# A change to a kernel

A Trainium2 kernel in Tile for eight cores. Each change is traced through the code before it is run; then its result is given, and at the end why.

## The inputs

From the reference program:

~~~python
kernel_name = 'mk_seq_postln_d1_jaxref_r4_6c9aba'
~~~

The reference program's inputs, by name, type and shape, before any split over the cores:

~~~text
L0_attn_x: bfloat16 [1, 4096, 256]
L0_attn_Wq: bfloat16 [256, 256]
L0_attn_bq: bfloat16 [256]
L0_attn_Wk: bfloat16 [256, 64]
L0_attn_bk: bfloat16 [64]
L0_attn_Wv: bfloat16 [256, 64]
L0_attn_bv: bfloat16 [64]
L0_attn_Wo: bfloat16 [256, 256]
L0_attn_bo: bfloat16 [256]
L0_ffn_W_r: bfloat16 [256, 256]
L0_ffn_W_k: bfloat16 [256, 256]
L0_ffn_W_v: bfloat16 [256, 256]
L0_ffn_mu_r: bfloat16 [256]
L0_ffn_mu_k: bfloat16 [256]
~~~

## The kernel

This version passes the check below.

~~~python
from concourse import bass, mybir
from concourse.libnrt import PhysicalAddress, get_dma_mask_from_physical, logical_to_physical_core_id
from concourse.masks import make_identity
BF = mybir.dt.bfloat16
F32 = mybir.dt.float32
ACT = mybir.ActivationFunctionType
ALU = mybir.AluOpType
ENG = mybir.EngineType
NEG = -1.0e30
def input_shard_spec():
    return {}
def kernel(tc, ins, outs):
    nc = tc.nc
    x = ins["L0_attn_x"]
    out = outs[0]
    groups = [list(range(8))]
    with (
        tc.sbuf_pool(name="const", bufs=1) as cp,
        tc.sbuf_pool(name="work", bufs=2) as wp,
        tc.psum_pool(name="ps_s", bufs=2) as ps_s,
        tc.psum_pool(name="ps_a", bufs=2) as ps_a,
        tc.psum_pool(name="ps_t", bufs=1) as ps_t,
        tc.psum_pool(name="ps_o", bufs=1) as ps_o,
    ):
        junk = cp.tile([128, 512], BF, name="junk")
        nc.vector.memset(junk[:], 0.0)
        brow = cp.tile([128, 704], BF, name="brow")
        nc.vector.memset(brow[:], 0.0)
        pid = nc.sync.partition_id()
        x_sb = cp.tile([128, 5, 256], BF, name="x_sb")
        wq = cp.tile([128, 2, 256], BF, name="wq")
        wk = cp.tile([128, 2, 64], BF, name="wk")
        wv = cp.tile([128, 2, 64], BF, name="wv")
        wo = cp.tile([128, 2, 256], BF, name="wo")
        wr = cp.tile([128, 2, 256], BF, name="wr")
        wkf = cp.tile([128, 2, 256], BF, name="wkf")
        wvf = cp.tile([128, 2, 256], BF, name="wvf")
        vm = cp.tile([16, 128], BF, name="vm")
        dummy = cp.tile([128, 1], F32, name="dummy")
        def kxn(ap):
            return ap.rearrange("(o p) n -> p o n", p=128)
        def xrows(start, n):
            return x[0, bass.ds(start, n), :].rearrange("(t p) c -> p t c", p=128)
        nc.vector.memset(vm[:], 0.0)
        nc.scalar.dma_start(wk[:], kxn(ins["L0_attn_Wk"][:, :]))
        nc.scalar.dma_start(wq[:], kxn(ins["L0_attn_Wq"][:, :]))
        nc.scalar.activation(dummy[:], junk[:, 0:1], ACT.Exp)
        braw = cp.tile([1, 320], BF, name="braw")
        nc.gpsimd.dma_start(braw[:, 0:256], ins["L0_attn_bq"][:].unsqueeze(0))
        nc.gpsimd.dma_start(braw[:, 256:320], ins["L0_attn_bk"][:].unsqueeze(0))
        nc.sync.dma_start(x_sb[:, 1:3, :], xrows(pid * 512, 256))
        nc.sync.dma_start(x_sb[:, 0:1, :], xrows((pid * 512 + 3968) % 4096, 128))
        nc.sync.dma_start(x_sb[:, 3:5, :], xrows(pid * 512 + 256, 256))
        nc.sync.dma_start(wv[:], kxn(ins["L0_attn_Wv"][:, :]))
        nc.sync.dma_start(brow[0:1, 384:448], ins["L0_attn_bv"][:].unsqueeze(0))
        nc.sync.dma_start(wr[:], kxn(ins["L0_ffn_W_r"][:, :]))
        nc.sync.dma_start(vm[0:2, :], ins["L0_ffn_mu_r"][:].rearrange("(o p) -> o p", p=128))
        nc.sync.dma_start(vm[2:4, :], ins["L0_ffn_mu_k"][:].rearrange("(o p) -> o p", p=128))
        nc.sync.dma_start(wo[:], kxn(ins["L0_attn_Wo"][:, :]))
        nc.sync.dma_start(brow[0:1, 448:704], ins["L0_attn_bo"][:].unsqueeze(0))
        nc.sync.dma_start(wkf[:], kxn(ins["L0_ffn_W_k"][:, :]))
        nc.sync.dma_start(wvf[:], kxn(ins["L0_ffn_W_v"][:, :]))
        ident = cp.tile([128, 128], BF, name="ident")
        make_identity(nc, ident[:])
        row0 = cp.tile([128, 512], BF, name="row0")
        nc.gpsimd.memset(row0[:], 0.0)
        nc.gpsimd.memset(row0[0:1, :], 1.0)
        gm = cp.tile([128, 4], F32, name="gm")
        nc.gpsimd.memset(gm[:], 1.0)
        for hf in range(2):
            sl = gm[64 * hf : 64 * hf + 64, :]
            nc.gpsimd.affine_select(out=sl, in_=sl, compare_op=ALU.is_ge, fill=0.0,
                                    base=0, pattern=[[-16, 4]], channel_multiplier=1)
            nc.gpsimd.affine_select(out=sl, in_=sl, compare_op=ALU.is_ge, fill=0.0,
                                    base=15, pattern=[[16, 4]], channel_multiplier=-1)
        mm = cp.tile([128, 64], BF, name="mm")
        mx = cp.tile([128, 64], BF, name="mx")
        lm = cp.tile([128, 2, 128], BF, name="lm")
        lx = cp.tile([128, 2, 128], BF, name="lx")
        nc.gpsimd.memset(mm[:], 0.0)
        nc.gpsimd.memset(mx[:], 0.0)
        nc.gpsimd.memset(lm[:], 0.0)
        for hf in range(2):
            rows = slice(64 * hf, 64 * hf + 64)
            nc.gpsimd.affine_select(out=mm[rows, :], in_=mm[rows, :], compare_op=ALU.is_ge, fill=NEG,
                                    base=0, pattern=[[1, 64]], channel_multiplier=-1)
            nc.gpsimd.affine_select(out=mx[rows, :], in_=mx[rows, :], compare_op=ALU.is_gt, fill=NEG,
                                    base=0, pattern=[[-1, 64]], channel_multiplier=1)
            nc.gpsimd.memset(mm[64 * hf : 64 * hf + 1, :], NEG)
            for k in range(2):
                idr = ident[rows, 64 * hf : 64 * hf + 64]
                nc.vector.tensor_copy(lm[rows, k, 64:128], idr)
                nc.vector.tensor_copy(lx[rows, k, 0:64], idr)
                nc.vector.tensor_copy(lx[rows, k, 64:128], idr)
                nc.vector.memset(lm[64 * hf : 64 * hf + 1, k, 64:128], 0.0)
        tbl = cp.tile([128, 2, 8], F32, name="tbl")
        nc.gpsimd.memset(tbl[:], 0.0)
        nc.gpsimd.memset(tbl[:, 0, 0:1], 1.0)
        nc.gpsimd.memset(tbl[:, 1, 1:8], 1.0)
        ppid = nc.gpsimd.partition_id()
        core = cp.tile([128, 2], F32, name="core")
        nc.gpsimd.tensor_copy(core[:], tbl[:, :, bass.ds(ppid, 1)].rearrange("p a b -> p (a b)"))
        for hf in range(2):
            row = slice(64 * hf, 64 * hf + 1)
            nc.gpsimd.tensor_scalar(lm[row, 1, 0:64], lm[row, 1, 0:64], core[row, 0:1], None, op0=ALU.add)
            nc.gpsimd.tensor_scalar(lx[row, 1, :], lx[row, 1, :], core[row, 0:1], None, op0=ALU.max)
        nhalf = cp.tile([128, 1], F32, name="nhalf")
        nc.gpsimd.memset(nhalf[:], -0.5)
        nc.vector.tensor_copy(brow[0:1, 256:384].rearrange("a (g e d) -> a g e d", g=4, e=2),
                              braw[:, 256:320].rearrange("a (g d) -> a g d", g=4).unsqueeze(2).to_broadcast([1, 4, 2, 16]))
        nc.vector.tensor_copy(brow[0:1, 0:256].rearrange("a (j g r) -> a g j r", j=2, g=4),
                              braw[:, 0:256].rearrange("a (g j r) -> a g j r", g=4, j=2))
        wk2 = cp.tile([128, 2, 4, 2, 16], BF, name="wk2")
        for e in range(2):
            nc.vector.tensor_copy(wk2[:, :, :, e, :], wk[:].rearrange("p o (g d) -> p o g d", g=4))
        wq2 = cp.tile([128, 2, 2, 4, 32], BF, name="wq2")
        for o in range(2):
            nc.vector.tensor_copy(wq2[:, o].rearrange("p j g r -> p g j r"),
                                  wq[:, o, :].rearrange("p (g j r) -> p g j r", g=4, j=2))
        xT = cp.tile([128, 2, 640], BF, name="xT")
        kr = cp.tile([128, 640], BF, name="kr")
        k4 = cp.tile([128, 4, 640], BF, name="k4")
        qT = cp.tile([128, 2, 514], BF, name="qT")
        vv = cp.tile([128, 9, 4, 17], BF, name="vv")
        nc.gpsimd.memset(vv[:, :, :, 16:17], 1.0)
        starts = [0, 128, 256, 384, 512, 64, 192, 320, 448]
        muc = cp.tile([128, 8], F32, name="muc")
        o_sb = cp.tile([128, 5, 256], BF, name="o_sb")
        rl = cp.tile([128, 5, 16], F32, name="rl")
        zT = cp.tile([128, 2, 514], BF, name="zT")
        z_sb = cp.tile([128, 5, 256], BF, name="z_sb")
        mine = cp.tile([128, 4, 256], BF, name="mine")
        every = cp.tile([128, 7, 4, 256], BF, name="every")
        outv = out[0].rearrange("(r t p) f -> t p r f", r=8, t=4)
        def warm(n):
            s = ps_s.tile([128, 1024], F32, name="s", tag="s")
            for i in range(n):
                nc.tensor.matmul(s[:, 0:512], lhsT=junk[:, 0:128], rhs=junk[:], start=True, stop=True)
        def columns(dst, src, n):
            pc = ps_a.tile([128, 16], BF, name="pc", tag="a")
            nc.tensor.transpose(pc[:], src[:], ident[0:16, 0:16])
            nc.vector.tensor_copy(dst, pc[:, 0:n])
        def xt(t, eng):
            pt = ps_t.tile([128, 2, 128], BF, name="pt", tag="t")
            for o in range(2):
                nc.tensor.transpose(pt[:, o, :], x_sb[:, t, 128 * o : 128 * o + 128], ident[:])
            dst = xT[:, :, 128 * t : 128 * t + 128]
            if eng == "v":
                nc.vector.tensor_copy(dst, pt[:])
            else:
                nc.scalar.copy(dst, pt[:])
        def kproj(t0, t1):
            c0, c1 = 128 * t0, 128 * t1
            pk = ps_a.tile([128, 512], F32, name="pk", tag="a")
            for o in range(2):
                nc.tensor.matmul(pk[:, 0 : c1 - c0], lhsT=wk2[:, o].rearrange("p g e d -> p (g e d)"),
                                 rhs=xT[:, o, c0:c1], start=(o == 0), stop=False)
            nc.tensor.matmul(pk[:, 0 : c1 - c0], lhsT=brow[:, 256:384], rhs=row0[:, 0 : c1 - c0], start=False, stop=True)
            nc.scalar.copy(kr[:, c0:c1], pk[:, 0 : c1 - c0])
            for i in range(4):
                nc.vector.tensor_scalar(k4[:, i, c0:c1], kr[:, c0:c1], gm[:, i : i + 1], None, op0=ALU.mult)
        def qproj(t0, t1, jj):
            c1 = 128 * t1
            q0 = max(128 * t0, 127)
            n = c1 - q0
            pq = ps_a.tile([128, 512], F32, name="pq", tag="a")
            for o in range(2):
                nc.tensor.matmul(pq[:, 0:n], lhsT=wq2[:, o, jj].rearrange("p g r -> p (g r)"),
                                 rhs=xT[:, o, q0:c1], start=(o == 0), stop=False)
            nc.tensor.matmul(pq[:, 0:n], lhsT=brow[:, 128 * jj : 128 * jj + 128], rhs=row0[:, 0:n], start=False, stop=True)
            skip = 128 - q0 if q0 < 128 else 0
            nc.vector.tensor_copy(qT[:, jj, q0 + skip - 128 : c1 - 128], pq[:, skip:n])
            if skip:
                nc.vector.tensor_copy(qT[:, jj, 512:513], pq[:, 0:1])
        def vproj(w0, w1):
            pv = ps_a.tile([128, 5, 64], F32, name="pv", tag="a")
            for w in range(w0, w1):
                for o in range(2):
                    nc.tensor.matmul(pv[:, w - w0, :], lhsT=xT[:, o, starts[w] : starts[w] + 128], rhs=wv[:, o, :],
                                     start=(w == w0 and o == 0), stop=False, skip_group_check=True)
            n = w1 - w0
            nc.tensor.matmul(pv[:, 0:n, :], lhsT=row0[:, 0:128], rhs=brow[:, 384:448].unsqueeze(1).to_broadcast([128, n, 64]),
                             start=False, stop=True, skip_group_check=True)
            nc.vector.tensor_copy(vv[:, w0:w1, :, 0:16], pv[:, 0:n, :].rearrange("p w (g d) -> p w g d", g=4))
        def head(v, jj):
            return 4 * (v // 2) + 2 * jj + v % 2
        probs = {}
        def scores(p, kind, fill=0):
            s = ps_s.tile([128, 1024], F32, name="s", tag="s")
            if kind == 2:
                l, m = lx[:, 1 if p == 0 else 0, :], mx
            else:
                l, m = lm[:, 1 if p + kind == 0 else 0, :], mm
            for _ in range(fill + 1):
                for hf in range(2):
                    rows = slice(64 * hf, 64 * hf + 64)
                    nc.tensor.matmul(s[:, 512 * hf : 512 * hf + 512], lhsT=l[rows],
                                     rhs=m[rows, :].unsqueeze(1).to_broadcast([64, 8, 64]),
                                     start=True, stop=False, skip_group_check=True)
            for i in range(4):
                for hf in range(2):
                    rows = slice(64 * hf, 64 * hf + 64)
                    c = 512 * hf + 128 * i
                    for par in range(2) if kind == 2 else (kind,):
                        b = 2 * p + par
                        if kind == 2:
                            dst, k0, n = s[64 * par : 64 * par + 64, c : c + 128], 64 * b, 64
                        else:
                            dst, k0, n = s[:, c : c + 128], 64 + 64 * b, 128
                        nc.tensor.matmul(dst, lhsT=k4[rows, i, k0 : k0 + n], rhs=qT[rows, :, 64 * b : 64 * b + 64],
                                         start=False, stop=(i == 3), skip_group_check=True)
            pr = wp.tile([128, 1024], BF, name=f"p{kind}", tag=f"p{kind}")
            nc.scalar.activation(pr[:], s[:], ACT.Exp, scale=0.25)
            probs[p, kind] = pr
        def values_main(p):
            po = ps_o.tile([128, 16, 17], F32, name="po", tag="o")
            probs[p, "o"] = po
            for v in range(8):
                for jj in range(2):
                    c = 128 * v + 64 * jj
                    for par in range(2):
                        win = (5 + p) if par == 0 else p + 1
                        nc.tensor.matmul(po[64 * par : 64 * par + 64, head(v, jj), :], lhsT=probs[p, par][:, c : c + 64],
                                         rhs=vv[:, win, v // 2, :], start=(v == 0 and jj == 0), stop=False,
                                         skip_group_check=True)
        def values_extra(p):
            po = probs[p, "o"]
            for v in range(8):
                for jj in range(2):
                    c = 128 * v + 64 * jj
                    for par in range(2):
                        q = slice(64 * par, 64 * par + 64)
                        nc.tensor.matmul(po[q, head(v, jj), :], lhsT=probs[p, 2][q, c : c + 64], rhs=vv[q, p, v // 2, :],
                                         start=False, stop=(v == 7 and jj == 1), skip_group_check=True)
            normalize(p + 1, po, 128)
        def normalize(t, po, n):
            nc.vector.reciprocal(rl[0:n, t, :], po[0:n, :, 16])
            nc.vector.tensor_tensor(
                o_sb[0:n, t, :].rearrange("p (h d) -> p h d", h=16), po[0:n, :, 0:16],
                rl[0:n, t, :].unsqueeze(2).to_broadcast([n, 16, 16]), op=ALU.mult)
        def scores_halo():
            s = ps_s.tile([128, 2, 512], F32, name="s", tag="s")
            for i in range(4):
                for hf in range(2):
                    rows = slice(64 * hf, 64 * hf + 64)
                    nc.tensor.matmul(s[:, hf, 2 * i : 2 * i + 2], lhsT=k4[rows, i, 0:128], rhs=qT[rows, :, 512:513],
                                     start=(i == 0), stop=(i == 3), skip_group_check=True)
            ph = wp.tile([128, 2, 8], BF, name="ph", tag="ph")
            nc.scalar.activation(ph[:], s[:, :, 0:8], ACT.Exp, scale=0.25)
            probs["halo"] = ph
        def values_halo():
            ph = probs["halo"]
            po = ps_o.tile([128, 16, 17], F32, name="po", tag="o")
            for v in range(8):
                for jj in range(2):
                    c = 2 * (v % 4) + jj
                    nc.tensor.matmul(po[0:1, head(v, jj), :], lhsT=ph[:, v // 4, c : c + 1],
                                     rhs=vv[:, 0, v // 2, :], start=(v == 0 and jj == 0), stop=(v == 7 and jj == 1),
                                     skip_group_check=True)
            normalize(0, po, 1)
        def layernorm(dst, src, n):
            st = wp.tile([128, 6], F32, name="st", tag="st")
            mv = wp.tile([128, 2], F32, name="mv", tag="mv")
            ve = wp.tile([128, 2], F32, name="ve", tag="ve")
            nc.vector.bn_stats(st[0:n, :], src)
            nc.vector.bn_aggr(mv[0:n, :], st[0:n, :])
            nc.vector.tensor_scalar(ve[0:n, 0:1], mv[0:n, 1:2], 1e-5, None, op0=ALU.add)
            nc.gpsimd.tensor_tensor(ve[0:n, 1:2], ve[0:n, 0:1], nhalf[0:n, :], op=ALU.pow)
            return lambda: nc.vector.tensor_scalar(dst, src, mv[0:n, 0:1], ve[0:n, 1:2], op0=ALU.subtract, op1=ALU.mult)
        pend = {}
        def rows_of(t):
            return 1 if t == 0 else 128
        def o_transpose(t):
            n = rows_of(t)
            pt = ps_t.tile([128, 2, 128], BF, name="pot", tag="t")
            for o in range(2):
                nc.tensor.transpose(pt[:, o, 0:n], o_sb[0:n, t, 128 * o : 128 * o + 128], ident[0:n, 0:n])
            oT = wp.tile([128, 2, 128], BF, name="oT", tag="oT")
            nc.scalar.copy(oT[:, :, 0:n], pt[:, :, 0:n])
            pend["oT", t] = oT
        def project_out(t):
            n, oT = rows_of(t), pend["oT", t]
            y = ps_a.tile([128, 256], F32, name="y", tag="a")
            xs = slice(127, 128) if t == 0 else slice(0, 128)
            nc.tensor.matmul(y[0:n, :], lhsT=ident[:, xs], rhs=x_sb[:, t, :], start=True, stop=False)
            nc.tensor.matmul(y[0:n, :], lhsT=row0[:, 0:n], rhs=brow[:, 448:704], start=False, stop=False)
            for o in range(2):
                nc.tensor.matmul(y[0:n, :], lhsT=oT[:, o, 0:n], rhs=wo[:, o, :], start=False, stop=(o == 1))
            pend["z", t] = layernorm(z_sb[0:n, t, :], y[0:n, :], n)
        def z_apply(t):
            pend["z", t]()
        def z_transpose(t):
            n = rows_of(t)
            pz = ps_t.tile([128, 2, 128], BF, name="pz", tag="t")
            for o in range(2):
                nc.tensor.transpose(pz[:, o, 0:n], z_sb[0:n, t, 128 * o : 128 * o + 128], ident[0:n, 0:n])
            if t == 0:
                nc.vector.tensor_scalar(zT[:, :, 0:1], pz[:, :, 0:1], core[:, 1:2], None, op0=ALU.mult)
            else:
                nc.vector.tensor_copy(zT[:, :, 128 * t - 127 : 128 * t + 1], pz[:])
        wT = {}
        def ffn_weight(name):
            w = {"r": wr, "k": wkf, "v": wvf}[name]
            pw = ps_a.tile([128, 2, 256], BF, name="pw", tag="a")
            for co in range(2):
                for do in range(2):
                    nc.tensor.transpose(pw[:, co, 128 * do : 128 * do + 128],
                                        w[:, do, 128 * co : 128 * co + 128], ident[:])
            wt = cp.tile([128, 2, 256], BF, name=f"w{name}T")
            if name == "v":
                nc.vector.tensor_scalar(wt[:], pw[:], 0.5, None, op0=ALU.mult)
                wT["v"] = wt
                return
            nc.vector.tensor_copy(wt[:], pw[:])
            i = 0 if name == "r" else 2
            for s in range(2):
                ws = cp.tile([128, 2, 256], BF, name=f"w{name}T{s}")
                for co in range(2):
                    c = 4 * s + i + co
                    nc.vector.tensor_scalar(ws[:, co, :], wt[:, co, :], muc[:, c : c + 1], None, op0=ALU.mult)
                wT[name, s] = ws
        def zs(t, s, o):
            c = 128 * t - 127 - s
            return zT[:, o, c : c + 128]
        def ffn_k(t):
            pk = ps_t.tile([128, 2, 128], F32, name="pkf", tag="t")
            for m in range(2):
                for s in range(2):
                    for o in range(2):
                        nc.tensor.matmul(pk[:, m, :], lhsT=wT["k", s][:, o, 128 * m : 128 * m + 128], rhs=zs(t, s, o),
                                         start=(m == 0 and s == 0 and o == 0), stop=(m == 1 and s == 1 and o == 1),
                                         skip_group_check=True)
            kl = wp.tile([128, 2, 128], BF, name="kl", tag="kl")
            nc.scalar.activation(kl[:], pk[:], ACT.Relu)
            ka = wp.tile([128, 2, 128], BF, name="ka", tag="ka")
            nc.vector.tensor_tensor(ka[:], kl[:], kl[:], op=ALU.mult)
            pend["ka", t] = ka
        def ffn_r(t):
            pr = ps_a.tile([128, 256], F32, name="pr", tag="a")
            for s in range(2):
                for o in range(2):
                    nc.tensor.matmul(pr[:], lhsT=zs(t, s, o), rhs=wT["r", s][:, o, :],
                                     start=(s == 0 and o == 0), stop=(s == 1 and o == 1))
            th = wp.tile([128, 256], F32, name="th", tag="th")
            nc.scalar.activation(th[:], pr[:], ACT.Tanh, scale=0.5)
            pend["th", t] = th
        def ffn_v(t):
            ka = pend["ka", t]
            pv = ps_a.tile([128, 256], F32, name="pvf", tag="a")
            for m in range(2):
                nc.tensor.matmul(pv[:], lhsT=ka[:, m, :], rhs=wT["v"][:, m, :], start=(m == 0), stop=(m == 1))
            gt = wp.tile([128, 256], F32, name="gt", tag="gt")
            nc.vector.scalar_tensor_tensor(gt[:], pend["th", t][:], 1.0, pv[:], op0=ALU.add, op1=ALU.mult)
            u = wp.tile([128, 256], F32, name="u", tag="u")
            nc.vector.tensor_tensor(u[:], gt[:], z_sb[:, t, :], op=ALU.add)
            pend["out", t] = layernorm(mine[:, t - 1, :], u[:], 128)
        def out_apply(t):
            pend["out", t]()
        def send(cc, t):
            for arm in tc.SwitchCoreId([ENG.Pool, ENG.SP], n=256):
                rank = arm.logical % 8
                if rank:
                    dst = logical_to_physical_core_id(arm.logical - rank, arm.node_id_4, trn_type="TRN2")
                    pa = PhysicalAddress.from_phys(dst, node_id=arm.node_id_4)
                    cc.remote_dma(every[:, rank - 1, t, :], mine[:, t, :], remote_sem=cc.sems[t], pid=pa.pnc,
                                  routing_id=pa.rid, dma_engine_mask=get_dma_mask_from_physical(arm.pa.phys, dst))
                else:
                    if t == 0:
                        cc.wait_entry_barrier(synchronizes=[every[:]])
                    inc = 0
                    for r in range(1, 8):
                        src = logical_to_physical_core_id(arm.logical + r, arm.node_id_4, trn_type="TRN2")
                        inc += bin(get_dma_mask_from_physical(src, arm.pa.phys)).count("1")
                    cc.wait_inc(cc.sems[t], inc, acquire=[every[:, :, t, :]])
                    nc.sync.dma_start(outv[t][:, 0, :], mine[:, t, :])
                    nc.sync.dma_start(outv[t][:, 1:8, :], every[:, :, t, :])
        with (
            tc.collective(replica_groups=groups, shared_outs=[every[:]], sems=4) as cc,
            tc.manual_schedule(engines={ENG.PE, ENG.Activation, ENG.DVE, ENG.Pool}),
        ):
            warm(7)
            xt(1, "v")
            warm(1)
            xt(0, "s")
            kproj(0, 2)
            qproj(0, 2, 0)
            qproj(0, 2, 1)
            scores(0, 0, fill=2)
            vproj(0, 2)
            xt(2, "v")
            vproj(5, 6)
            scores(0, 1, fill=1)
            xt(3, "s")
            xt(4, "v")
            scores(0, 2)
            kproj(2, 5)
            values_main(0)
            qproj(2, 5, 0)
            qproj(2, 5, 1)
            values_extra(0)
            scores(1, 0)
            vproj(2, 5)
            vproj(6, 9)
            scores_halo()
            o_transpose(1)
            scores(1, 1)
            columns(muc[:, 0:4], vm, 4)
            nc.vector.tensor_scalar(muc[:, 4:8], muc[:, 0:4], -1.0, 1.0, op0=ALU.mult, op1=ALU.add)
            project_out(1)
            values_halo()
            scores(1, 2)
            values_main(1)
            o_transpose(0)
            z_apply(1)
            values_extra(1)
            ffn_weight("k")
            project_out(0)
            scores(2, 0)
            z_transpose(1)
            o_transpose(2)
            scores(2, 1)
            z_apply(0)
            ffn_weight("r")
            project_out(2)
            scores(2, 2)
            z_transpose(0)
            values_main(2)
            ffn_weight("v")
            z_apply(2)
            values_extra(2)
            scores(3, 0)
            ffn_k(1)
            ffn_r(1)
            z_transpose(2)
            o_transpose(3)
            scores(3, 1)
            ffn_v(1)
            project_out(3)
            scores(3, 2)
            ffn_k(2)
            ffn_r(2)
            values_main(3)
            z_apply(3)
            out_apply(1)
            values_extra(3)
            ffn_v(2)
            send(cc, 0)
            z_transpose(3)
            o_transpose(4)
            ffn_k(3)
            out_apply(2)
            project_out(4)
            ffn_r(3)
            send(cc, 1)
            ffn_v(3)
            z_apply(4)
            z_transpose(4)
            ffn_k(4)
            out_apply(3)
            ffn_r(4)
            send(cc, 2)
            ffn_v(4)
            out_apply(4)
            send(cc, 3)
~~~

## The check

Each version is built for the chip and then run in the instruction-level simulator with its race detector on. The run must end, and the outputs must be finite and agree with the reference within bounds. A version can fail by a data race, a semaphore race, a deadlock, NaN or inf, wrong values, a read of memory that it has not written, or a refusal by the build. The simulator fills memory that was never written with NaN and refuses most reads of bytes that still belong to an earlier tile. Tile gives a tile its slot at its first write; tiles of one tag take their slots in the order in which the code first writes them, while other ready work may be reordered; a deadlock over slots is found when the kernel is built. The race detector takes semaphore waits and drains, with what follows from them, as order. Queue order serves between TensorE's matmuls and transposes, except in the row-tile case below; on another engine it does not order a compute instruction's write after an earlier compute instruction's read, whatever the distance. It also counts as data races, when nothing orders them, two engines on one PSUM bank and 32-partition quadrant, reads included; two matmuls from different row tiles of one tiling mode into one bank and quadrant; and two Pool instructions in which different Q7 cores both read or both write the same 16 partitions, the cores being counted from each operand's start partition. A wait on an engine's compute instruction covers its earlier compute instructions. Most reads of SBUF or PSUM bytes last written under another tensor's name are refused, padding included.

## Change 1, to the kernel above

~~~diff
--- before.py
+++ after.py
@@ -6,7 +6,7 @@
 ACT = mybir.ActivationFunctionType
 ALU = mybir.AluOpType
 ENG = mybir.EngineType
-NEG = -1.0e30
+NEG = -(2.0**100)
 def input_shard_spec():
     return {}
 def kernel(tc, ins, outs):
@@ -21,12 +21,10 @@
         tc.psum_pool(name="ps_a", bufs=2) as ps_a,
         tc.psum_pool(name="ps_t", bufs=1) as ps_t,
         tc.psum_pool(name="ps_o", bufs=1) as ps_o,
+        tc.manual_schedule(engines={ENG.PE, ENG.Activation, ENG.DVE, ENG.Pool}),
     ):
-        junk = cp.tile([128, 512], BF, name="junk")
-        nc.vector.memset(junk[:], 0.0)
+        braw = cp.tile([1, 320], BF, name="braw")
         brow = cp.tile([128, 704], BF, name="brow")
-        nc.vector.memset(brow[:], 0.0)
-        pid = nc.sync.partition_id()
         x_sb = cp.tile([128, 5, 256], BF, name="x_sb")
         wq = cp.tile([128, 2, 256], BF, name="wq")
         wk = cp.tile([128, 2, 64], BF, name="wk")
@@ -36,93 +34,25 @@
         wkf = cp.tile([128, 2, 256], BF, name="wkf")
         wvf = cp.tile([128, 2, 256], BF, name="wvf")
         vm = cp.tile([16, 128], BF, name="vm")
+        junk = cp.tile([128, 128], BF, name="junk")
         dummy = cp.tile([128, 1], F32, name="dummy")
-        def kxn(ap):
-            return ap.rearrange("(o p) n -> p o n", p=128)
-        def xrows(start, n):
-            return x[0, bass.ds(start, n), :].rearrange("(t p) c -> p t c", p=128)
-        nc.vector.memset(vm[:], 0.0)
-        nc.scalar.dma_start(wk[:], kxn(ins["L0_attn_Wk"][:, :]))
-        nc.scalar.dma_start(wq[:], kxn(ins["L0_attn_Wq"][:, :]))
-        nc.scalar.activation(dummy[:], junk[:, 0:1], ACT.Exp)
-        braw = cp.tile([1, 320], BF, name="braw")
-        nc.gpsimd.dma_start(braw[:, 0:256], ins["L0_attn_bq"][:].unsqueeze(0))
-        nc.gpsimd.dma_start(braw[:, 256:320], ins["L0_attn_bk"][:].unsqueeze(0))
-        nc.sync.dma_start(x_sb[:, 1:3, :], xrows(pid * 512, 256))
-        nc.sync.dma_start(x_sb[:, 0:1, :], xrows((pid * 512 + 3968) % 4096, 128))
-        nc.sync.dma_start(x_sb[:, 3:5, :], xrows(pid * 512 + 256, 256))
-        nc.sync.dma_start(wv[:], kxn(ins["L0_attn_Wv"][:, :]))
-        nc.sync.dma_start(brow[0:1, 384:448], ins["L0_attn_bv"][:].unsqueeze(0))
-        nc.sync.dma_start(wr[:], kxn(ins["L0_ffn_W_r"][:, :]))
-        nc.sync.dma_start(vm[0:2, :], ins["L0_ffn_mu_r"][:].rearrange("(o p) -> o p", p=128))
-        nc.sync.dma_start(vm[2:4, :], ins["L0_ffn_mu_k"][:].rearrange("(o p) -> o p", p=128))
-        nc.sync.dma_start(wo[:], kxn(ins["L0_attn_Wo"][:, :]))
-        nc.sync.dma_start(brow[0:1, 448:704], ins["L0_attn_bo"][:].unsqueeze(0))
-        nc.sync.dma_start(wkf[:], kxn(ins["L0_ffn_W_k"][:, :]))
-        nc.sync.dma_start(wvf[:], kxn(ins["L0_ffn_W_v"][:, :]))
         ident = cp.tile([128, 128], BF, name="ident")
-        make_identity(nc, ident[:])
-        row0 = cp.tile([128, 512], BF, name="row0")
-        nc.gpsimd.memset(row0[:], 0.0)
-        nc.gpsimd.memset(row0[0:1, :], 1.0)
+        row0 = cp.tile([128, 128], BF, name="row0")
+        nhalf = cp.tile([128, 1], F32, name="nhalf")
         gm = cp.tile([128, 4], F32, name="gm")
-        nc.gpsimd.memset(gm[:], 1.0)
-        for hf in range(2):
-            sl = gm[64 * hf : 64 * hf + 64, :]
-            nc.gpsimd.affine_select(out=sl, in_=sl, compare_op=ALU.is_ge, fill=0.0,
-                                    base=0, pattern=[[-16, 4]], channel_multiplier=1)
-            nc.gpsimd.affine_select(out=sl, in_=sl, compare_op=ALU.is_ge, fill=0.0,
-                                    base=15, pattern=[[16, 4]], channel_multiplier=-1)
         mm = cp.tile([128, 64], BF, name="mm")
         mx = cp.tile([128, 64], BF, name="mx")
         lm = cp.tile([128, 2, 128], BF, name="lm")
         lx = cp.tile([128, 2, 128], BF, name="lx")
-        nc.gpsimd.memset(mm[:], 0.0)
-        nc.gpsimd.memset(mx[:], 0.0)
-        nc.gpsimd.memset(lm[:], 0.0)
-        for hf in range(2):
-            rows = slice(64 * hf, 64 * hf + 64)
-            nc.gpsimd.affine_select(out=mm[rows, :], in_=mm[rows, :], compare_op=ALU.is_ge, fill=NEG,
-                                    base=0, pattern=[[1, 64]], channel_multiplier=-1)
-            nc.gpsimd.affine_select(out=mx[rows, :], in_=mx[rows, :], compare_op=ALU.is_gt, fill=NEG,
-                                    base=0, pattern=[[-1, 64]], channel_multiplier=1)
-            nc.gpsimd.memset(mm[64 * hf : 64 * hf + 1, :], NEG)
-            for k in range(2):
-                idr = ident[rows, 64 * hf : 64 * hf + 64]
-                nc.vector.tensor_copy(lm[rows, k, 64:128], idr)
-                nc.vector.tensor_copy(lx[rows, k, 0:64], idr)
-                nc.vector.tensor_copy(lx[rows, k, 64:128], idr)
-                nc.vector.memset(lm[64 * hf : 64 * hf + 1, k, 64:128], 0.0)
         tbl = cp.tile([128, 2, 8], F32, name="tbl")
-        nc.gpsimd.memset(tbl[:], 0.0)
-        nc.gpsimd.memset(tbl[:, 0, 0:1], 1.0)
-        nc.gpsimd.memset(tbl[:, 1, 1:8], 1.0)
-        ppid = nc.gpsimd.partition_id()
         core = cp.tile([128, 2], F32, name="core")
-        nc.gpsimd.tensor_copy(core[:], tbl[:, :, bass.ds(ppid, 1)].rearrange("p a b -> p (a b)"))
-        for hf in range(2):
-            row = slice(64 * hf, 64 * hf + 1)
-            nc.gpsimd.tensor_scalar(lm[row, 1, 0:64], lm[row, 1, 0:64], core[row, 0:1], None, op0=ALU.add)
-            nc.gpsimd.tensor_scalar(lx[row, 1, :], lx[row, 1, :], core[row, 0:1], None, op0=ALU.max)
-        nhalf = cp.tile([128, 1], F32, name="nhalf")
-        nc.gpsimd.memset(nhalf[:], -0.5)
-        nc.vector.tensor_copy(brow[0:1, 256:384].rearrange("a (g e d) -> a g e d", g=4, e=2),
-                              braw[:, 256:320].rearrange("a (g d) -> a g d", g=4).unsqueeze(2).to_broadcast([1, 4, 2, 16]))
-        nc.vector.tensor_copy(brow[0:1, 0:256].rearrange("a (j g r) -> a g j r", j=2, g=4),
-                              braw[:, 0:256].rearrange("a (g j r) -> a g j r", g=4, j=2))
         wk2 = cp.tile([128, 2, 4, 2, 16], BF, name="wk2")
-        for e in range(2):
-            nc.vector.tensor_copy(wk2[:, :, :, e, :], wk[:].rearrange("p o (g d) -> p o g d", g=4))
         wq2 = cp.tile([128, 2, 2, 4, 32], BF, name="wq2")
-        for o in range(2):
-            nc.vector.tensor_copy(wq2[:, o].rearrange("p j g r -> p g j r"),
-                                  wq[:, o, :].rearrange("p (g j r) -> p g j r", g=4, j=2))
         xT = cp.tile([128, 2, 640], BF, name="xT")
         kr = cp.tile([128, 640], BF, name="kr")
         k4 = cp.tile([128, 4, 640], BF, name="k4")
         qT = cp.tile([128, 2, 514], BF, name="qT")
         vv = cp.tile([128, 9, 4, 17], BF, name="vv")
-        nc.gpsimd.memset(vv[:, :, :, 16:17], 1.0)
         starts = [0, 128, 256, 384, 512, 64, 192, 320, 448]
         muc = cp.tile([128, 8], F32, name="muc")
         o_sb = cp.tile([128, 5, 256], BF, name="o_sb")
@@ -132,34 +62,110 @@
         mine = cp.tile([128, 4, 256], BF, name="mine")
         every = cp.tile([128, 7, 4, 256], BF, name="every")
         outv = out[0].rearrange("(r t p) f -> t p r f", r=8, t=4)
-        def warm(n):
-            s = ps_s.tile([128, 1024], F32, name="s", tag="s")
+        def kxn(ap):
+            return ap.rearrange("(o p) n -> p o n", p=128)
+        def xrows(start, n):
+            return x[0, bass.ds(start, n), :].rearrange("(t p) c -> p t c", p=128)
+        pid = nc.sync.partition_id()
+        nc.scalar.dma_start(wk[:], kxn(ins["L0_attn_Wk"][:, :]))
+        nc.scalar.dma_start(wq[:], kxn(ins["L0_attn_Wq"][:, :]))
+        nc.sync.dma_start(x_sb[:, 1:3, :], xrows(pid * 512, 256))
+        nc.sync.dma_start(x_sb[:, 0:1, :], xrows((pid * 512 + 3968) % 4096, 128))
+        nc.sync.dma_start(x_sb[:, 3:5, :], xrows(pid * 512 + 256, 256))
+        nc.sync.dma_start(wv[:], kxn(ins["L0_attn_Wv"][:, :]))
+        nc.sync.dma_start(wkf[:], kxn(ins["L0_ffn_W_k"][:, :]))
+        nc.sync.dma_start(wo[:], kxn(ins["L0_attn_Wo"][:, :]))
+        nc.sync.dma_start(wr[:], kxn(ins["L0_ffn_W_r"][:, :]))
+        nc.sync.dma_start(wvf[:], kxn(ins["L0_ffn_W_v"][:, :]))
+        nc.gpsimd.dma_start(braw[:, 0:256], ins["L0_attn_bq"][:].unsqueeze(0))
+        nc.gpsimd.dma_start(braw[:, 256:320], ins["L0_attn_bk"][:].unsqueeze(0))
+        nc.vector.memset(junk[:], 0.0)
+        nc.scalar.activation(dummy[:], junk[:, 0:1], ACT.Exp)
+        nc.vector.memset(ident[:], 0.0)
+        nc.vector.memset(mm[:], 0.0)
+        nc.gpsimd.affine_select(out=ident[:], in_=ident[:], compare_op=ALU.not_equal, fill=1.0,
+                                base=0, pattern=[[-1, 128]], channel_multiplier=1)
+        for hf in range(2):
+            rows = slice(64 * hf, 64 * hf + 64)
+            nc.gpsimd.affine_select(out=mm[rows, :], in_=mm[rows, :], compare_op=ALU.is_ge, fill=NEG,
+                                    base=0, pattern=[[1, 64]], channel_multiplier=-1)
+        nc.vector.memset(brow[:], 0.0)
+        nc.vector.memset(row0[:], 0.0)
+        nc.vector.memset(row0[0:1, :], 1.0)
+        nc.vector.memset(lm[:], 0.0)
+        nc.vector.memset(tbl[:], 0.0)
+        nc.vector.memset(tbl[:, 0, 0:1], 1.0)
+        nc.vector.memset(tbl[:, 1, 1:8], 1.0)
+        nc.vector.memset(nhalf[:], -0.5)
+        nc.vector.memset(vv[:, :, :, 16:17], 1.0)
+        nc.vector.memset(vm[:], 0.0)
+        for e in range(2):
+            nc.vector.tensor_copy(wk2[:, :, :, e, :], wk[:].rearrange("p o (g d) -> p o g d", g=4))
+        for o in range(2):
+            nc.vector.tensor_copy(wq2[:, o].rearrange("p j g r -> p g j r"),
+                                  wq[:, o, :].rearrange("p (g j r) -> p g j r", g=4, j=2))
+        for hf in range(2):
+            rows = slice(64 * hf, 64 * hf + 64)
+            idr = ident[rows, 64 * hf : 64 * hf + 64]
+            nc.vector.tensor_copy(lm[rows, :, 64:128], idr.unsqueeze(1).to_broadcast([64, 2, 64]))
+            nc.vector.tensor_copy(lx[rows].rearrange("p a (b c) -> p (a b) c", b=2),
+                                  idr.unsqueeze(1).to_broadcast([64, 4, 64]))
+        nc.vector.tensor_reduce(gm[:], ident[:].rearrange("p (h i d) -> p i h d", h=2, i=4), axis=mybir.AxisListType.XY,
+                                op=ALU.add)
+        nc.vector.tensor_scalar(mx[:], mm[:], -1.0, NEG, op0=ALU.mult, op1=ALU.add)
+        for hf in range(2):
+            nc.vector.memset(lm[64 * hf : 64 * hf + 1, :, 64:128], 0.0)
+            nc.vector.memset(mm[64 * hf : 64 * hf + 1, :], NEG)
+        nc.vector.tensor_copy(brow[0:1, 256:384].rearrange("a (g e d) -> a g e d", g=4, e=2),
+                              braw[:, 256:320].rearrange("a (g d) -> a g d", g=4).unsqueeze(2).to_broadcast([1, 4, 2, 16]))
+        nc.vector.tensor_copy(brow[0:1, 0:256].rearrange("a (j g r) -> a g j r", j=2, g=4),
+                              braw[:, 0:256].rearrange("a (g j r) -> a g j r", g=4, j=2))
+        ppid = nc.gpsimd.partition_id()
+        nc.gpsimd.tensor_copy(core[:], tbl[:, :, bass.ds(ppid, 1)].rearrange("p a b -> p (a b)"))
+        for hf in range(2):
+            row = slice(64 * hf, 64 * hf + 1)
+            nc.gpsimd.tensor_copy(lm[row, 1, 0:64], core[row, 0:1].to_broadcast([1, 64]))
+            nc.gpsimd.tensor_copy(lx[row, 1, :].rearrange("p (b c) -> p b c", b=2)[:, :, 1:64],
+                                  core[row, 0:1].unsqueeze(1).to_broadcast([1, 2, 63]))
+        nc.gpsimd.dma_start(brow[0:1, 384:448], ins["L0_attn_bv"][:].unsqueeze(0))
+        nc.gpsimd.dma_start(vm[0:2, :], ins["L0_ffn_mu_r"][:].rearrange("(o p) -> o p", p=128))
+        nc.gpsimd.dma_start(vm[2:4, :], ins["L0_ffn_mu_k"][:].rearrange("(o p) -> o p", p=128))
+        nc.gpsimd.dma_start(brow[0:1, 448:704], ins["L0_attn_bo"][:].unsqueeze(0))
+        filled = []
+        po_now = [ps_o.tile([128, 512], F32, name="po", tag="o")]
+        def fill(n):
             for i in range(n):
-                nc.tensor.matmul(s[:, 0:512], lhsT=junk[:, 0:128], rhs=junk[:], start=True, stop=True)
+                nc.tensor.matmul(po_now[0][:, 272:512], lhsT=junk[:], rhs=junk[:, 0:1].to_broadcast([128, 240]),
+                                 start=not filled, stop=False, skip_group_check=True)
+                filled.append(1)
         def columns(dst, src, n):
             pc = ps_a.tile([128, 16], BF, name="pc", tag="a")
             nc.tensor.transpose(pc[:], src[:], ident[0:16, 0:16])
             nc.vector.tensor_copy(dst, pc[:, 0:n])
+        def copy(eng, dst, src):
+            if eng == "v":
+                nc.vector.tensor_copy(dst, src)
+            else:
+                nc.scalar.copy(dst, src)
         def xt(t, eng):
             pt = ps_t.tile([128, 2, 128], BF, name="pt", tag="t")
             for o in range(2):
                 nc.tensor.transpose(pt[:, o, :], x_sb[:, t, 128 * o : 128 * o + 128], ident[:])
             dst = xT[:, :, 128 * t : 128 * t + 128]
-            if eng == "v":
-                nc.vector.tensor_copy(dst, pt[:])
-            else:
-                nc.scalar.copy(dst, pt[:])
-        def kproj(t0, t1):
+            copy(eng, dst, pt[:])
+        def kproj(t0, t1, eng):
             c0, c1 = 128 * t0, 128 * t1
             pk = ps_a.tile([128, 512], F32, name="pk", tag="a")
             for o in range(2):
                 nc.tensor.matmul(pk[:, 0 : c1 - c0], lhsT=wk2[:, o].rearrange("p g e d -> p (g e d)"),
                                  rhs=xT[:, o, c0:c1], start=(o == 0), stop=False)
-            nc.tensor.matmul(pk[:, 0 : c1 - c0], lhsT=brow[:, 256:384], rhs=row0[:, 0 : c1 - c0], start=False, stop=True)
-            nc.scalar.copy(kr[:, c0:c1], pk[:, 0 : c1 - c0])
-            for i in range(4):
+            nc.tensor.matmul(pk[:, 0 : c1 - c0], lhsT=brow[:, 256:384], rhs=row0[:, 0:1].to_broadcast([128, c1 - c0]), start=False, stop=True)
+            copy(eng, kr[:, c0:c1], pk[:, 0 : c1 - c0])
+        def kmask(t0, t1, which=range(4)):
+            c0, c1 = 128 * t0, 128 * t1
+            for i in which:
                 nc.vector.tensor_scalar(k4[:, i, c0:c1], kr[:, c0:c1], gm[:, i : i + 1], None, op0=ALU.mult)
-        def qproj(t0, t1, jj):
+        def qproj(t0, t1, jj, eng):
             c1 = 128 * t1
             q0 = max(128 * t0, 127)
             n = c1 - q0
@@ -167,11 +173,11 @@
             for o in range(2):
                 nc.tensor.matmul(pq[:, 0:n], lhsT=wq2[:, o, jj].rearrange("p g r -> p (g r)"),
                                  rhs=xT[:, o, q0:c1], start=(o == 0), stop=False)
-            nc.tensor.matmul(pq[:, 0:n], lhsT=brow[:, 128 * jj : 128 * jj + 128], rhs=row0[:, 0:n], start=False, stop=True)
+            nc.tensor.matmul(pq[:, 0:n], lhsT=brow[:, 128 * jj : 128 * jj + 128], rhs=row0[:, 0:1].to_broadcast([128, n]), start=False, stop=True)
             skip = 128 - q0 if q0 < 128 else 0
-            nc.vector.tensor_copy(qT[:, jj, q0 + skip - 128 : c1 - 128], pq[:, skip:n])
+            copy(eng, qT[:, jj, q0 + skip - 128 : c1 - 128], pq[:, skip:n])
             if skip:
-                nc.vector.tensor_copy(qT[:, jj, 512:513], pq[:, 0:1])
+                copy(eng, qT[:, jj, 512:513], pq[:, 0:1])
         def vproj(w0, w1):
             pv = ps_a.tile([128, 5, 64], F32, name="pv", tag="a")
             for w in range(w0, w1):
@@ -185,18 +191,18 @@
         def head(v, jj):
             return 4 * (v // 2) + 2 * jj + v % 2
         probs = {}
-        def scores(p, kind, fill=0):
+        def scores(p, kind, fill_n=0):
             s = ps_s.tile([128, 1024], F32, name="s", tag="s")
             if kind == 2:
                 l, m = lx[:, 1 if p == 0 else 0, :], mx
             else:
                 l, m = lm[:, 1 if p + kind == 0 else 0, :], mm
-            for _ in range(fill + 1):
-                for hf in range(2):
-                    rows = slice(64 * hf, 64 * hf + 64)
-                    nc.tensor.matmul(s[:, 512 * hf : 512 * hf + 512], lhsT=l[rows],
-                                     rhs=m[rows, :].unsqueeze(1).to_broadcast([64, 8, 64]),
-                                     start=True, stop=False, skip_group_check=True)
+            for hf in range(2):
+                rows = slice(64 * hf, 64 * hf + 64)
+                nc.tensor.matmul(s[:, 512 * hf : 512 * hf + 512], lhsT=l[rows],
+                                 rhs=m[rows, :].unsqueeze(1).to_broadcast([64, 8, 64]),
+                                 start=True, stop=False, skip_group_check=True)
+            fill(fill_n)
             for i in range(4):
                 for hf in range(2):
                     rows = slice(64 * hf, 64 * hf + 64)
@@ -213,7 +219,8 @@
             nc.scalar.activation(pr[:], s[:], ACT.Exp, scale=0.25)
             probs[p, kind] = pr
         def values_main(p):
-            po = ps_o.tile([128, 16, 17], F32, name="po", tag="o")
+            po_now[0] = ps_o.tile([128, 512], F32, name="po", tag="o")
+            po = po_now[0][:, 0:272].rearrange("p (h d) -> p h d", h=16)
             probs[p, "o"] = po
             for v in range(8):
                 for jj in range(2):
@@ -250,7 +257,8 @@
             probs["halo"] = ph
         def values_halo():
             ph = probs["halo"]
-            po = ps_o.tile([128, 16, 17], F32, name="po", tag="o")
+            po_now[0] = ps_o.tile([128, 512], F32, name="po", tag="o")
+            po = po_now[0][:, 0:272].rearrange("p (h d) -> p h d", h=16)
             for v in range(8):
                 for jj in range(2):
                     c = 2 * (v % 4) + jj
@@ -258,15 +266,19 @@
                                      rhs=vv[:, 0, v // 2, :], start=(v == 0 and jj == 0), stop=(v == 7 and jj == 1),
                                      skip_group_check=True)
             normalize(0, po, 1)
-        def layernorm(dst, src, n):
+        def layernorm(dst, src, n, eng="v"):
             st = wp.tile([128, 6], F32, name="st", tag="st")
             mv = wp.tile([128, 2], F32, name="mv", tag="mv")
             ve = wp.tile([128, 2], F32, name="ve", tag="ve")
             nc.vector.bn_stats(st[0:n, :], src)
             nc.vector.bn_aggr(mv[0:n, :], st[0:n, :])
-            nc.vector.tensor_scalar(ve[0:n, 0:1], mv[0:n, 1:2], 1e-5, None, op0=ALU.add)
-            nc.gpsimd.tensor_tensor(ve[0:n, 1:2], ve[0:n, 0:1], nhalf[0:n, :], op=ALU.pow)
-            return lambda: nc.vector.tensor_scalar(dst, src, mv[0:n, 0:1], ve[0:n, 1:2], op0=ALU.subtract, op1=ALU.mult)
+            nc.vector.tensor_scalar(ve[0:n, 1:2], mv[0:n, 1:2], 1e-5, None, op0=ALU.add)
+            nc.gpsimd.tensor_tensor(ve[0:n, 0:1], ve[0:n, 1:2], nhalf[0:n, :], op=ALU.pow)
+            if eng == "v":
+                return lambda: nc.vector.tensor_scalar(dst, src, mv[0:n, 0:1], ve[0:n, 0:1], op0=ALU.subtract,
+                                                       op1=ALU.mult)
+            nc.vector.scalar_tensor_tensor(ve[0:n, 1:2], mv[0:n, 0:1], -1.0, ve[0:n, 0:1], op0=ALU.mult, op1=ALU.mult)
+            return lambda: nc.scalar.activation(dst, src, ACT.Identity, scale=ve[0:n, 0:1], bias=ve[0:n, 1:2])
         pend = {}
         def rows_of(t):
             return 1 if t == 0 else 128
@@ -299,7 +311,7 @@
             else:
                 nc.vector.tensor_copy(zT[:, :, 128 * t - 127 : 128 * t + 1], pz[:])
         wT = {}
-        def ffn_weight(name):
+        def ffn_weight(name, eng):
             w = {"r": wr, "k": wkf, "v": wvf}[name]
             pw = ps_a.tile([128, 2, 256], BF, name="pw", tag="a")
             for co in range(2):
@@ -308,17 +320,19 @@
                                         w[:, do, 128 * co : 128 * co + 128], ident[:])
             wt = cp.tile([128, 2, 256], BF, name=f"w{name}T")
             if name == "v":
-                nc.vector.tensor_scalar(wt[:], pw[:], 0.5, None, op0=ALU.mult)
-                wT["v"] = wt
-                return
-            nc.vector.tensor_copy(wt[:], pw[:])
-            i = 0 if name == "r" else 2
-            for s in range(2):
-                ws = cp.tile([128, 2, 256], BF, name=f"w{name}T{s}")
-                for co in range(2):
-                    c = 4 * s + i + co
-                    nc.vector.tensor_scalar(ws[:, co, :], wt[:, co, :], muc[:, c : c + 1], None, op0=ALU.mult)
-                wT[name, s] = ws
+                if eng == "v":
+                    nc.vector.tensor_scalar(wt[:], pw[:], 0.5, None, op0=ALU.mult)
+                else:
+                    nc.scalar.activation(wt[:], pw[:], ACT.Copy, scale=0.5)
+            else:
+                copy(eng, wt[:], pw[:])
+            wT[name] = wt
+        def ffn_scale(name, s, eng):
+            ws = cp.tile([128, 2, 256], BF, name=f"w{name}T{s}")
+            for co in range(2):
+                c = 4 * s + (0 if name == "r" else 2) + co
+                eng.tensor_scalar(ws[:, co, :], wT[name][:, co, :], muc[:, c : c + 1], None, op0=ALU.mult)
+            wT[name, s] = ws
         def zs(t, s, o):
             c = 128 * t - 127 - s
             return zT[:, o, c : c + 128]
@@ -352,7 +366,7 @@
             gt = wp.tile([128, 256], F32, name="gt", tag="gt")
             nc.vector.scalar_tensor_tensor(gt[:], pend["th", t][:], 1.0, pv[:], op0=ALU.add, op1=ALU.mult)
             u = wp.tile([128, 256], F32, name="u", tag="u")
-            nc.vector.tensor_tensor(u[:], gt[:], z_sb[:, t, :], op=ALU.add)
+            (nc.gpsimd if t < 4 else nc.vector).tensor_tensor(u[:], gt[:], z_sb[:, t, :], op=ALU.add)
             pend["out", t] = layernorm(mine[:, t - 1, :], u[:], 128)
         def out_apply(t):
             pend["out", t]()
@@ -374,90 +388,95 @@
                     cc.wait_inc(cc.sems[t], inc, acquire=[every[:, :, t, :]])
                     nc.sync.dma_start(outv[t][:, 0, :], mine[:, t, :])
                     nc.sync.dma_start(outv[t][:, 1:8, :], every[:, :, t, :])
-        with (
-            tc.collective(replica_groups=groups, shared_outs=[every[:]], sems=4) as cc,
-            tc.manual_schedule(engines={ENG.PE, ENG.Activation, ENG.DVE, ENG.Pool}),
-        ):
-            warm(7)
-            xt(1, "v")
-            warm(1)
-            xt(0, "s")
-            kproj(0, 2)
-            qproj(0, 2, 0)
-            qproj(0, 2, 1)
-            scores(0, 0, fill=2)
-            vproj(0, 2)
-            xt(2, "v")
-            vproj(5, 6)
-            scores(0, 1, fill=1)
-            xt(3, "s")
-            xt(4, "v")
-            scores(0, 2)
-            kproj(2, 5)
-            values_main(0)
-            qproj(2, 5, 0)
-            qproj(2, 5, 1)
-            values_extra(0)
-            scores(1, 0)
-            vproj(2, 5)
-            vproj(6, 9)
-            scores_halo()
-            o_transpose(1)
-            scores(1, 1)
-            columns(muc[:, 0:4], vm, 4)
-            nc.vector.tensor_scalar(muc[:, 4:8], muc[:, 0:4], -1.0, 1.0, op0=ALU.mult, op1=ALU.add)
-            project_out(1)
-            values_halo()
-            scores(1, 2)
-            values_main(1)
-            o_transpose(0)
-            z_apply(1)
-            values_extra(1)
-            ffn_weight("k")
-            project_out(0)
-            scores(2, 0)
-            z_transpose(1)
-            o_transpose(2)
-            scores(2, 1)
-            z_apply(0)
-            ffn_weight("r")
-            project_out(2)
-            scores(2, 2)
-            z_transpose(0)
-            values_main(2)
-            ffn_weight("v")
-            z_apply(2)
-            values_extra(2)
-            scores(3, 0)
-            ffn_k(1)
-            ffn_r(1)
-            z_transpose(2)
-            o_transpose(3)
-            scores(3, 1)
-            ffn_v(1)
-            project_out(3)
-            scores(3, 2)
-            ffn_k(2)
-            ffn_r(2)
-            values_main(3)
-            z_apply(3)
+        fill(6)
+        fill(6)
+        xt(1, "v")
+        fill(2)
+        xt(0, "s")
+        fill(2)
+        kproj(0, 2, "s")
+        qproj(0, 2, 0, "v")
+        kmask(0, 2)
+        qproj(0, 2, 1, "s")
+        xt(2, "s")
+        scores(0, 0, 5)
+        xt(3, "s")
+        vproj(0, 2)
+        xt(4, "s")
+        scores(0, 1, 1)
+        kproj(2, 5, "s")
+        vproj(5, 6)
+        qproj(2, 5, 0, "v")
+        kmask(2, 5)
+        scores(0, 2)
+        qproj(2, 5, 1, "v")
+        values_main(0)
+        columns(muc[:, 0:4], vm, 4)
+        scores(1, 0)
+        ffn_weight("r", "s")
+        values_extra(0)
+        nc.vector.tensor_scalar(muc[:, 4:8], muc[:, 0:4], -1.0, 1.0, op0=ALU.mult, op1=ALU.add)
+        scores(1, 1)
+        vproj(2, 5)
+        vproj(6, 9)
+        ffn_scale("r", 0, nc.gpsimd)
+        ffn_scale("r", 1, nc.gpsimd)
+        o_transpose(1)
+        scores(1, 2)
+        values_main(1)
+        project_out(1)
+        scores_halo()
+        scores(2, 0)
+        values_extra(1)
+        ffn_weight("k", "s")
+        z_apply(1)
+        o_transpose(2)
+        values_halo()
+        scores(2, 1)
+        z_transpose(1)
+        project_out(2)
+        o_transpose(0)
+        ffn_scale("k", 0, nc.vector)
+        scores(2, 2)
+        values_main(2)
+        project_out(0)
+        z_apply(2)
+        ffn_scale("k", 1, nc.vector)
+        values_extra(2)
+        scores(3, 0)
+        z_apply(0)
+        z_transpose(2)
+        z_transpose(0)
+        ffn_weight("v", "v")
+        o_transpose(3)
+        scores(3, 1)
+        ffn_k(1)
+        ffn_r(1)
+        project_out(3)
+        scores(3, 2)
+        values_main(3)
+        ffn_v(1)
+        z_apply(3)
+        values_extra(3)
+        ffn_k(2)
+        ffn_r(2)
+        z_transpose(3)
+        o_transpose(4)
+        with tc.collective(replica_groups=groups, shared_outs=[every[:]], sems=4) as cc:
+            ffn_v(2)
             out_apply(1)
-            values_extra(3)
-            ffn_v(2)
             send(cc, 0)
-            z_transpose(3)
-            o_transpose(4)
+            project_out(4)
             ffn_k(3)
+            ffn_r(3)
             out_apply(2)
-            project_out(4)
-            ffn_r(3)
+            z_apply(4)
             send(cc, 1)
             ffn_v(3)
-            z_apply(4)
             z_transpose(4)
             ffn_k(4)
+            ffn_r(4)
             out_apply(3)
-            ffn_r(4)
             send(cc, 2)
             ffn_v(4)
             out_apply(4)
~~~

### Trace

1. The hunks, in order.
 - `NEG` becomes `-(2.0**100)`.
 - `tc.manual_schedule` now covers the whole body. `junk` and `row0` shrink to 128 columns, and tiles are declared first.
 - Set-up: memsets move from Pool to DVE. `ident`, `gm`, `mx`, `lm` and `lx` are built in new ways, and the small bias and `vm` DMAs move to Pool.
 - `warm` becomes `fill`, which writes columns 272:512 of a whole-bank `po`.
 - `kproj`, `kmask` and `qproj` get an engine choice; bias operands become `row0[:, 0:1].to_broadcast`.
 - `layernorm` swaps the two columns of `ve`. `ffn_weight` splits off `ffn_scale`, and `u` goes to Pool for t<4.
 - The call order changes, and `tc.collective` opens late, inside the manual schedule.

2. Masks. `mm` is 0 where j>=p and NEG elsewhere, from `pattern=[[1, 64]], channel_multiplier=-1`. The old `mx` was 0 where p>j and NEG elsewhere. The new line gives -mm+NEG: mm=0 gives NEG, and mm=NEG gives 2^100-2^100. Does rounding leave a residue? A power of two is exact in bf16 and fp32, so the result is 0. Row 0 of each half has mm=0 when `mx` reads it, because `nc.vector.memset(mm[64 * hf : 64 * hf + 1, :], NEG)` comes later in DVE order with Tile's dependency; mx row 0 is all NEG, as before. Scaled by 0.25, Exp gives 0 and nothing overflows.

3. `gm`. Partition p has its single identity one at column 64h+16i+d. Summing h and d leaves a one at i=(p%64)//16: p=0 gives i=0, p=79 gives i=0, p=127 gives i=3. The old two `affine_select` bounds gave the same. The reduction runs along the free axis, which VectorE can do, with an F32 output.

4. `lm` and `lx`. Every element of `lx` is written: two halves of 64 rows, each 4 blocks of 64 columns. `lm` is zeroed, then columns 64:128 get the identity, then row 0 of each half is zeroed there. The old add put `core` on zeros in columns 0:64; the copy writes the same value. The old max on `lx` row 0 left 1 at column 0 of each block and `core` elsewhere; the new copy writes columns 1:64 only, 2x63 elements, leaving the ones. Operands of each copy start at the same partition, 0 or 64.

5. Pool cores. `core[:]` is written from partition 0, so partition 64 belongs to core 4; the later read `core[64:65, 0:1]` is served by core 0. The Trainium skill's GPSIMD page says consecutive Pool instructions are no barrier between cores. This is a tracked read-after-write on one tile, for which Tile creates the semaphore. Do two Pool writes with different cores meet the same bytes? The `mm` selects cover rows 0:64 and 64:128, while the whole-tile memset is now on DVE; `ident` is one select. `u`, `pow` and `ffn_scale` all start at partition 0. No pair on the same bytes remains.

6. First reads. `junk`, `brow`, `row0`, `vm`, `tbl`, `nhalf` and `vv[..., 16:17]` get DVE memsets before their readers. The Pool DMAs into `brow` and `vm` follow those memsets through Tile's dependencies. `row0[:, 0:1]` is 1 in row 0 and 0 below, so the broadcast bias equals the old one; `row0[:, 0:128]` in `vproj` still fits.

7. PSUM space: `ps_s` 2x2 banks, `ps_a` 2, `ps_t` 1, `ps_o` 1, total 8. `po` at 512 F32 fills exactly one bank. Does `fill` clear an open group? Only the first fill has `start=True`. Fills occur in the opening calls, in `scores(0, 0, 5)` and in `scores(0, 1, 1)`, all before `values_main(0)` replaces `po_now[0]`; later `fill(0)` emits nothing. The old tile is never read, so its slot is released after the last fill. Then `start=(v == 0 and jj == 0)` clears each half's quadrants.

8. Slot order under fixed program order: does any first write wait on a later release? Tag "a", two slots:
 - `project_out(1)` then `pw` of "k" occupy two; `z_apply(1)` follows, before `project_out(2)`.
 - y2 and y0 are both freed by `z_apply(2)` and `z_apply(0)` before `ffn_weight("v", "v")`.
 - pw_v, pr1, y3, pvf1: y3 takes pw_v's slot and pvf1 takes pr1's after Tanh. `z_apply(3)` comes before pr2.
 - At the end, y4 and pr3 are both held; `z_apply(4)` comes before `ffn_v(3)`.
 
 Every release lies earlier in the program.

9. `mv` and `ve`, two slots. Layernorms run z1; z2, z0; z3, out1; out2; z4; out3; out4. At `ffn_v(2)`, out1 is held but z3 was freed by `z_apply(3)`. At `project_out(4)`, out1 was freed by `out_apply(1)`, while out2 is held until `out_apply(2)`. Never three at once. `u` is the same: u1 and u2 coexist, then u1 goes. Tag "oT": oT1, oT2, oT0, oT3, oT4, each consumed by its projection before a third is made.

10. `po` and probabilities. `values_main(1)` to `values_extra(1)` closes before `values_halo()`, which closes before `values_main(2)`. Does `scores(2, 0)` before `values_extra(1)` starve? It needs the p0 buffer of p=0, last read in `values_main(0)`. `scores(2, 2)` needs (0,2), last read in `values_extra(0)`. Both are earlier. Tag "t" tiles are evacuated inside their own function.

11. Data order. `scores(1, 0)` reads k4 192:320 and qT 128:192, made by `kmask(2, 5)` and both late `qproj` calls. `values_main(1)` uses windows 6 and 2, from `vproj(6, 9)` and `vproj(2, 5)`. `o_transpose(0)` follows `values_halo()`. `ffn_k(1)` reads zT from column 0, after `z_transpose(0)` and `z_transpose(1)`. `ffn_scale("r", ...)` follows the second `muc` write.

12. Legality and bank sharing. New Pool operands (`wT`, `muc`, `gt`, `z_sb`, `u`) are all SBUF; Pool cannot touch PSUM. `qproj(0, 2, 1, "s")` makes both its reads on ACT. `layernorm` reads `ve[0:n, 1:2]` into `ve[0:n, 0:1]`, and the lambda uses column 0. The ACT layernorm branch is never called. Row tiles hf=0 and hf=1 still write separate banks of `s`; the interposed fill writes the `po` bank.

13. Collective. Opening it late only delays readiness; nothing touches `every` before. All four `send` calls are inside it, and rank 0 still waits `cc.sems[t]` with the same count. Rank 0 reaches entry without data from others. The swapped nesting of the two contexts is builder behaviour that the printed lines do not decide.

14. Weighing: no fault found. The riskiest new accesses are the delayed `y`, `mv` and `ve` under fixed order, closed by `z_apply(3)` before `ffn_v(2)` and by `z_apply(1)` before `project_out(2)`. The exact NEG closes the `mx` derivation. The remaining doubt is the builder's view of the nesting and broadcasts. A pass is expected.

Verdict before the run: it passes the check (chance of passing: 83 in 100).

### Result

The version passed the check.

## Why change 1 passed

A near version read memory that it had not written, or went out of bounds:

~~~text
concourse.bass_interp.WorkerFailure: Worker process crashed during simulation: 1 (exit code 1), 2 (exit code 1), 3 (exit code 1), 4 (exit code 1), 5 (exit code 1), 6 (exit code 1), 7 (exit code 1), 8 (exit code 1)
Worker 1 raised RuntimeError: Attempt to read data for sbuf tensor xT_139 (id: 31) accessed memory that's partially uninitialized
(The other workers' errors are in this exception's `raised`, and on stderr.)
~~~

From that version to this one:

~~~diff
--- before.py
+++ after.py
@@ -7,5 +7,5 @@
 ALU = mybir.AluOpType
 ENG = mybir.EngineType
-NEG = -1.0e30
+NEG = -(2.0**100)
 def input_shard_spec():
     return {}
@@ -403,7 +403,7 @@
         xt(3, "s")
         vproj(0, 2)
+        xt(4, "s")
+        scores(0, 1, 1)
         kproj(2, 5, "s")
-        xt(4, "v")
-        scores(0, 1, 1)
         vproj(5, 6)
         qproj(2, 5, 0, "v")
~~~

A hand-ordered call list breaks when a producer is moved below its reader. `kproj(2, 5, "s")` has c0 = 256 and c1 = 640, so its matmuls read `xT[:, o, c0:c1]`, 384 columns. `xt(2, "s")` writes 256:384, `xt(3, "s")` 384:512 and `xt(4, "s")` 512:640. The passing version calls `xt(4, "s")`, then `scores(0, 1, 1)`, then `kproj(2, 5, "s")`, so all three pieces are written first.

The near version called `kproj(2, 5, "s")` before `xt(4, "v")`. Columns 512:640, 128 of the 384, had no writer yet. Tile tracks dependencies from accesses already traced, so the later write could only be ordered after the read, and PE was under `tc.manual_schedule`. The message, "sbuf tensor xT_139 ... partially uninitialized", fits exactly that. It names no instruction, but of the calls printed before that `xt(4, "v")`, only `kproj(2, 5, "s")` reads past column 511.

The deciding rule comes from the check's text and the message: a matmul's read of unwritten memory is refused. The original kernel also had `xt(4, "v")` ahead of `kproj(2, 5)`.

On a chip. No chip run of this version is shown, and a pass in the simulator leaves that open.

The trace in hindsight. The forecast was right. Step 11 comes nearest to the deciding order, but it checks k4, qT, `vv` and zT and never sets `xt(4, "s")` against the `xT` read of `kproj(2, 5, "s")`.

Step 11 is also false in "k4 192:320 and qT 128:192, made by `kmask(2, 5)` and both late `qproj` calls": `kmask(2, 5)` writes 256:640, so k4 192:256 comes from `kmask(0, 2)`.

Step 13 is false in "rank 0 still waits `cc.sems[t]`": `cc.wait_inc` declares the count by default, and the later output DMA reading `every[:, :, t, :]` waits for it.

Step 1 is false in giving `kmask` an engine choice: `def kmask(t0, t1, which=range(4))` takes no engine and always issues on `nc.vector`; only `kproj` and `qproj` of the three take `eng`.

The nesting of the two contexts, left open in step 13 as builder behaviour, is settled for this build by the pass, as is the broadcast doubt of step 14.

To carry over. When a manually scheduled call list is reordered, list the column range each call reads and check that every piece of it has a writer earlier in the list, including the last tile of a multi-tile read.
